# A change to a kernel

A Trainium2 kernel in Tile for eight cores. Each change is traced through the code before it is run; then its result is given, and at the end why.

## The inputs

From the reference program:

~~~python
kernel_name = 'mk_conv_attn_hybrid_d2_conv_nchw128_c48a10'
~~~

The reference program's inputs, by name, type and shape, before any split over the cores:

~~~text
x: bfloat16 [4, 128, 64, 64]
L0_conv_norm_w: bfloat16 [128]
L0_conv_norm_b: bfloat16 [128]
L0_conv_Wq: bfloat16 [128, 128]
L0_conv_bq: bfloat16 [128]
L0_conv_Wk: bfloat16 [128, 128]
L0_conv_bk: bfloat16 [128]
L0_conv_Wv: bfloat16 [128, 128]
L0_conv_bv: bfloat16 [128]
L0_conv_Wo: bfloat16 [128, 128]
L0_conv_bo: bfloat16 [128]
L1_attn_W_kv: bfloat16 [2048, 128]
L1_attn_q_proj: bfloat16 [8, 128]
L1_ffn_router_w: bfloat16 [128, 8]
L1_ffn_router_b: bfloat16 [8]
L1_ffn_expert_w: bfloat16 [8, 128, 128]
L1_ffn_expert_b: bfloat16 [8, 128]
~~~

## The kernel

This version passes the check below. Parts that the changes do not touch are left out, as marked.

~~~python
import contextlib
import ml_dtypes
import numpy as np
import concourse.bass as bass
from concourse import mybir
ACT = mybir.ActivationFunctionType
OP = mybir.AluOpType
AX = mybir.AxisListType
BF = mybir.dt.bfloat16
F32 = mybir.dt.float32
U32 = mybir.dt.uint32
I32 = mybir.dt.int32
GROUPS = [list(range(8))]
C = 128
GROUP_UNITS = [[0, 1, 2], [3]]
BIG = 1.0e30
PB = 9
LIMIT = -1.0
def input_shard_spec():
    return {"x": (("core_a", "core_b"), None, None, None)}
def const_tables():
    ident = np.eye(128, dtype=np.float32)
    gmat = np.kron(np.eye(32, dtype=np.float32), np.full((4, 4), 0.25, np.float32))
    hm = np.zeros((128, 8), np.float32)
    for j in range(4):
        for k in range(8):
            hm[32 * j + k, k] = 1.0
    first = np.ones((128, 128), np.float32)
    first[:, 0:96:12] = 0.0
    first[:, 96:128:4] = 0.0
    iota = np.tile(np.arange(8, dtype=np.float32), (128, 1))
    f = np.concatenate([ident, gmat, iota, first], axis=1)
    up = np.triu(np.ones((128, 128), np.float32))
    sel = np.zeros((128, 8, 128), np.float32)
    for e in range(8):
        sel[e, e, :] = 1.0
    b = np.concatenate([ident, up, 8.0 * up, np.full((128, 128), 8.0, np.float32), sel.reshape(128, 1024), hm], axis=1)
    pm = np.zeros((8, 128, 4, 8), np.float32)
    for p in range(8):
        for r in range(8):
            same = r // 2 == p // 2
            cur = same and p % 2 == 1 and r % 2 == 0
            pm[p, :, 0, r] = 1.0 if same else 0.0
            pm[p, :, 1, r] = 1.0 if cur else 0.0
            pm[p, :, 2, r] = 0.0 if same else -BIG
            pm[p, :, 3, r] = 0.0 if cur else -BIG
    return f, b.astype(ml_dtypes.bfloat16), pm.reshape(8 * 128, 32)
def kernel(tc, ins, outs):
# ... lines 49 to 56 left out
    with (
        tc.tile_pool(name="const", bufs=1) as cp,
        tc.tile_pool(name="work", bufs=2) as wp,
        tc.tile_pool(name="psum", bufs=1, space=bass.MemoryType.PSUM) as pp,
    ):
        main = contextlib.ExitStack()
        main.enter_context(tc.block(schedule_with_timeline_sim=True))
        def ps_w(dt=F32):
            return pp.tile([128, 512], dt, name="w", tag="w", bufs=2)
        def ps_s():
            return pp.tile([128, 2, 512], F32, name="s", tag="s", bufs=2)
        def ps_o(k, dt=F32):
            return pp.tile([128, 512], dt, name="o%d" % k, tag="o%d" % k, bufs=1)
        xk = cp.tile([128, 4096], BF, name="xk")
        xq = cp.tile([128, 2048], BF, name="xq")
        for i in range(4):
            nc.sync.dma_start(xk[:, i * 1024:(i + 1) * 1024], x[:, i * 1024:(i + 1) * 1024])
        wq, wk, wv, wo = [cp.tile([128, 128], BF, name=n) for n in ("wq", "wk", "wv", "wo")]
        for t, n in ((wq, "Wq"), (wk, "Wk"), (wv, "Wv"), (wo, "Wo")):
            nc.scalar.dma_start(t[:], ins["L0_conv_" + n][:, :])
        ft = cp.tile([128, 392], F32, name="ft")
        bt = cp.tile([128, 4 * 128 + 1024 + 8], BF, name="bt")
        nc.scalar.dma_start(bt[:, 0:128], btab_d[:, 0:128])
        nc.scalar.dma_start(ft[:], ftab_d[:, :])
        idf, gmat, iota, first = ft[:, 0:128], ft[:, 128:256], ft[:, 256:264], ft[:, 264:392]
        idb, triu, tri8, ones8 = (bt[:, 128 * i:128 * i + 128] for i in range(4))
        sel = bt[:, 512:1536].rearrange("p (e f) -> p e f", e=8)
        hmask = bt[:, 1536:1544]
        vecs_b = cp.tile([128, 8], BF, name="vecs_b")
        cols = ("norm_w", "norm_b", "bq", "bv")
        for i, n in enumerate(cols):
            nc.sync.dma_start(vecs_b[:, i:i + 1], ins["L0_conv_" + n].rearrange("(p o) -> p o", o=1))
        bo_r = cp.tile([1, 128], BF, name="bo_r")
        nc.sync.dma_start(bo_r[:], ins["L0_conv_bo"].rearrange("(o p) -> o p", o=1))
        nc.sync.dma_start(xq[:, 0:512], x[:, bass.ds((pid % 2) * 1536, 512)])
        nc.sync.dma_start(bt[:, 128:1544], btab_d[:, 128:1544])
        nc.sync.dma_start(xq[:, 512:1536], x[:, bass.ds((pid % 2) * 1536 + 512, 1024)])
        nc.sync.dma_start(xq[:, 1536:2048], x[:, bass.ds((pid % 2) * 512 + 3072, 512)])
        pm = cp.tile([128, 4, 8], F32, name="pm")
        nc.sync.dma_start(pm[:].rearrange("p a b -> p (a b)"), ptab_d[bass.ds(pid * 128, 128), :])
        wkv = wp.tile([128, 8, 2, 128], BF, name="wkv", tag="ks", bufs=3)
        nc.sync.dma_start(wkv[:], ins["L1_attn_W_kv"].rearrange("(h d k) c -> d h k c", h=8, k=2))
        qp = cp.tile([8, 128], BF, name="qp")
        nc.sync.dma_start(qp[:], ins["L1_attn_q_proj"][:, :])
        rw_b = cp.tile([128, 8], BF, name="rw_b")
        nc.sync.dma_start(rw_b[:], ins["L1_ffn_router_w"][:, :])
        rb_b = cp.tile([128, 8], BF, name="rb_b")
        nc.sync.dma_start(rb_b[:], ins["L1_ffn_router_b"].rearrange("(o e) -> o e", o=1).broadcast_to([128, 8]))
        ew = cp.tile([128, 8, 128], BF, name="ew")
        nc.sync.dma_start(ew[:], ins["L1_ffn_expert_w"].rearrange("e d c -> d e c"))
        eb = cp.tile([8, 128], BF, name="eb")
        nc.sync.dma_start(eb[:], ins["L1_ffn_expert_b"][:, :])
        nhalf = cp.tile([128, 4], F32, name="nhalf")
        nc.vector.memset(nhalf[:], -0.5)
        ones1 = cp.tile([1, 128], BF, name="ones1")
        nc.vector.memset(ones1[:], 1.0)
        vecs = cp.tile([128, 8], F32, name="vecs")
        nc.vector.tensor_copy(vecs[:, 0:4], vecs_b[:, 0:4])
        nw, nb_ = vecs[:, 0:1], vecs[:, 1:2]
        zero = cp.tile([128, 640], BF, name="zero")
# ... lines 117 to 121 left out
        wT = cp.tile([128, 3, 128], BF, name="wT")
        tp = ps_w(BF)
        for i, w in enumerate((wq, wk, wv)):
            nc.tensor.transpose(tp[:, i * 128:(i + 1) * 128], w[:], idb)
        nc.scalar.copy(wT[:].rearrange("p a b -> p (a b)"), tp[:, 0:384])
        SC = 128.0 ** -0.5
        mp = ps_w()
        nc.tensor.matmul(mp[:, 0:128], lhsT=wT[:, 0, :], rhs=wT[:, 1, :], start=True, stop=True)
        nc.tensor.matmul(mp[:, 128:256], lhsT=wT[:, 2, :], rhs=wo[:], start=True, stop=True)
        msb = cp.tile([128, 128], F32, name="msb")
        wvo = cp.tile([128, 128], F32, name="wvo")
        nc.scalar.copy(msb[:], mp[:, 0:128])
        nc.scalar.copy(wvo[:], mp[:, 128:256])
        st = cp.tile([128, 8, 6], F32, name="st")
        for i in range(8):
            nc.vector.bn_stats(st[:, i, :], xk[:, i * 512:(i + 1) * 512])
        mv = cp.tile([128, 2], F32, name="mv")
        nc.vector.bn_aggr(mv[:], st[:].rearrange("p a b -> p (a b)"))
        m2 = cp.tile([128, 2], F32, name="m2")
        nc.vector.tensor_copy(m2[:, 0:1], mv[:, 0:1])
        nc.vector.scalar_tensor_tensor(out=m2[:, 1:2], in0=mv[:, 0:1], scalar=mv[:, 0:1], in1=mv[:, 1:2], op0=OP.mult, op1=OP.add)
        gps = ps_w()
        nc.tensor.matmul(gps[:, 0:2], lhsT=gmat, rhs=m2[:], start=True, stop=True)
        gs = cp.tile([128, 8], F32, name="gs")
        nc.vector.tensor_copy(gs[:, 0:2], gps[:, 0:2])
        nc.vector.tensor_tensor(out=gs[:, 2:3], in0=gs[:, 0:1], in1=gs[:, 0:1], op=OP.mult)
        nc.vector.scalar_tensor_tensor(out=gs[:, 3:4], in0=gs[:, 1:2], scalar=1e-5, in1=gs[:, 2:3], op0=OP.add, op1=OP.subtract)
        nc.gpsimd.tensor_tensor(out=gs[:, 4:5], in0=gs[:, 3:4], in1=nhalf[:, 0:1], op=OP.pow)
        av = cp.tile([128, 4], F32, name="av")
        nc.vector.tensor_tensor(out=av[:, 0:1], in0=gs[:, 4:5], in1=nw, op=OP.mult)
        nc.vector.tensor_tensor(out=av[:, 1:2], in0=gs[:, 0:1], in1=av[:, 0:1], op=OP.mult)
        nc.vector.tensor_tensor(out=av[:, 2:3], in0=nb_, in1=av[:, 1:2], op=OP.subtract)
        a_c, b_c = av[:, 0:1], av[:, 2:3]
        ga = cp.tile([128, 128], BF, name="ga")
        va = cp.tile([128, 128], BF, name="va")
        nc.vector.tensor_scalar(out=ga[:], in0=msb[:], scalar1=a_c, scalar2=SC, op0=OP.mult, op1=OP.mult)
        nc.vector.tensor_scalar(out=va[:], in0=wvo[:], scalar1=a_c, scalar2=None, op0=OP.mult)
        bb = cp.tile([128, 128], F32, name="bb")
        nc.vector.tensor_copy(bb[:], b_c.broadcast_to([128, 128]))
        bvb = cp.tile([128, 128], BF, name="bvb")
        nc.vector.tensor_copy(bvb[:], vecs_b[:, 3:4].broadcast_to([128, 128]))
        cps = ps_w()
        nc.tensor.matmul(cps[:, 0:128], lhsT=bb[:], rhs=wvo[:], start=True, stop=False)
        nc.tensor.matmul(cps[:, 0:128], lhsT=bvb[:], rhs=wo[:], start=False, stop=False)
        nc.tensor.matmul(cps[:, 0:128], lhsT=ones1[:], rhs=bo_r[:], start=False, stop=True)
        nc.tensor.matmul(cps[:, 128:129], lhsT=msb[:], rhs=b_c, start=True, stop=False)
        nc.tensor.matmul(cps[:, 128:129], lhsT=wT[:, 1, :], rhs=vecs_b[:, 2:3], start=False, stop=True)
        crow = cp.tile([128, 128], F32, name="crow")
        nc.vector.tensor_copy(crow[:], cps[:, 0:128])
        qb = cp.tile([128, 1], F32, name="qb")
        nc.vector.tensor_scalar(out=qb[:], in0=cps[:, 128:129], scalar1=a_c, scalar2=SC, op0=OP.mult, op1=OP.mult)
        qt = cp.tile([128, 2048], BF, name="qt")
        def make_q(i):
            p = ps_w()
            nc.tensor.matmul(p[:], lhsT=ga[:], rhs=xq[:, i * 512:(i + 1) * 512], start=True, stop=True)
            nc.vector.tensor_scalar(out=qt[:, i * 512:(i + 1) * 512], in0=p[:], scalar1=a_c, scalar2=qb[:], op0=OP.mult, op1=OP.add)
        va_all = cp.tile([128, 32, 130], BF, name="va_all")
        nc.gpsimd.memset(va_all[:, :, 128:129], 1.0)
        def make_v(g):
            p = ps_w()
            for k in range(4):
                nc.tensor.matmul(p[:, k * 128:(k + 1) * 128], lhsT=xk[:, (4 * g + k) * 128:(4 * g + k + 1) * 128], rhs=va[:], start=True, stop=True)
            nc.vector.tensor_tensor(
                out=va_all[:, 4 * g:4 * g + 4, 0:128], in0=p[:].rearrange("p (a b) -> p a b", a=4),
                in1=crow[:].unsqueeze(1).broadcast_to([128, 4, 128]), op=OP.add,
            )
        onec = cp.tile([128, 1], BF, name="onec")
        nc.vector.memset(onec[:], 1.0)
        oner = cp.tile([1, 128], F32, name="oner")
        nc.vector.memset(oner[:], 1.0)
        kn = cp.tile([1, 2], F32, name="kn")
        unsafe = cp.tile([128, 4], F32, name="unsafe")
        def ps_g(k):
            return ps_o(k) if early[0] else ps_w()
        early = [True]
        def col_max(parts, dst):
            n = 4 * len(parts)
            pk = ps_g(0)
            for i, part in enumerate(parts):
                for c in range(4):
                    q = 4 * i + c
                    nc.tensor.matmul(pk[:, q:q + 1], lhsT=part[:, c * 128:(c + 1) * 128], rhs=onec[:], start=True, stop=True)
            m = wp.tile([128, 1], F32, name="cm")
            nc.vector.tensor_reduce(out=m[:], in_=pk[:, 0:n], axis=AX.X, op=OP.max)
            pr = ps_g(1)
            nc.tensor.transpose(pr[0:1, 0:128], m[:], idf)
            nc.vector.tensor_reduce(out=dst, in_=pr[0:1, 0:128], axis=AX.X, op=OP.max)
        def key_norms():
            parts = []
            for i in range(8):
                sq = wp.tile([128, 2, 512], BF, name="sq", tag="p", bufs=PB)
                nc.scalar.activation(sq[:, 0, :], xk[:, i * 512:(i + 1) * 512], ACT.Square)
                parts.append(sq[:, 0, :])
            col_max(parts, kn[:, 0:1])
        def guard(u):
            q = qt[:, u * 512:(u + 1) * 512]
            sq = wp.tile([128, 2, 512], BF, name="sq", tag="p", bufs=PB)
            nc.vector.tensor_tensor(out=sq[:, 0, :], in0=q, in1=q, op=OP.mult)
            qn = wp.tile([1, 2], F32, name="qn")
            col_max([sq[:, 0, :]], qn[:, 0:1])
            nc.vector.tensor_scalar(out=qn[:, 1:2], in0=qn[:, 0:1], scalar1=kn[:, 0:1], scalar2=LIMIT, op0=OP.mult, op1=OP.is_le)
            pb = ps_g(0)
            nc.tensor.matmul(pb[:, 0:1], lhsT=oner[:], rhs=qn[:, 1:2], start=True, stop=True)
            sf = wp.tile([128, 1], F32, name="sf")
            nc.vector.tensor_copy(sf[:], pb[:, 0:1])
            nc.vector.tensor_scalar(out=q, in0=q, scalar1=sf[:], scalar2=None, op0=OP.mult)
            nc.vector.tensor_scalar(out=unsafe[:, u:u + 1], in0=sf[:], scalar1=-1.0, scalar2=1.0, op0=OP.mult, op1=OP.add)
        make_q(0)
        key_norms()
        guard(0)
        early[0] = False
        xqT = cp.tile([128, 16, 128], BF, name="xqT")
        def make_xt(i):
            p = ps_w(BF)
            for k in range(4):
                nc.tensor.transpose(p[:, k * 128:(k + 1) * 128], xq[:, (4 * i + k) * 128:(4 * i + k + 1) * 128], idb)
            nc.vector.tensor_copy(xqT[:, 4 * i:4 * i + 4, :].rearrange("p a b -> p (a b)"), p[:])
        wkT = cp.tile([128, 8, 128], BF, name="wkT")
        wvT = cp.tile([128, 8, 128], BF, name="wvT")
        qsel = cp.tile([128, 4, 8, 32], BF, name="qsel")
        rbf = cp.tile([128, 8], F32, name="rbf")
        rwf = cp.tile([128, 8], F32, name="rwf")
        nc.gpsimd.memset(qsel[:], 0.0)
        def setup_rest():
            for k in range(1, 4):
                make_q(k)
                yield
                guard(k)
                yield
            for k in range(4):
                make_xt(k)
                yield
            for kv, dst in ((0, wkT), (1, wvT)):
                for g in range(2):
                    p = ps_w(BF)
                    for k in range(4):
                        nc.tensor.transpose(p[:, k * 128:(k + 1) * 128], wkv[:, 4 * g + k, kv, :], idb)
                    nc.vector.tensor_scalar(out=dst[:, 4 * g:4 * g + 4, :].rearrange("p a b -> p (a b)"), in0=p[:], scalar1=0.5, scalar2=None, op0=OP.mult)
                    yield
            p = ps_w(BF)
            nc.tensor.transpose(p[:, 0:8], qp[:], idb[0:8, 0:8])
            for u in range(4):
                for i in range(2):
                    nc.vector.tensor_scalar(
                        out=qsel[:, u].rearrange("p (j i) m -> p j i m", i=2)[:, :, i, 2 * (u % 3) + i],
                        in0=p[:, 0:8].rearrange("p (j i) -> p j i", i=2)[:, :, i], scalar1=1.0, scalar2=None, op0=OP.mult,
                    )
            nc.vector.tensor_copy(rbf[:], rb_b[:])
            nc.vector.tensor_copy(rwf[:], rw_b[:])
        r0s = [cp.tile([128, 4, 4, 32], BF, name="r0_%d" % g) for g in range(2)]
        w0s = [cp.tile([128, 4 * len(us), 4, 32], BF, name="w0_%d" % g) for g, us in enumerate(GROUP_UNITS)]
        ptall = cp.tile([128, 16, 128], BF, name="ptall")
        mv2 = cp.tile([128, 16, 2], F32, name="mv2")
        ve2 = cp.tile([128, 16], F32, name="ve2")
        rs2 = cp.tile([128, 16], F32, name="rs2")
        t2bs = {}
        for t in r0s + w0s + [ptall]:
            nc.gpsimd.memset(t[:], 0.0)
        ssbs = [cp.tile([128, 512], F32, name="ssb%d" % g) for g in range(2)]
        ebase = cp.tile([128, 4], F32, name="ebase")
        nc.vector.memset(ebase[:], float(np.e))
        one1 = cp.tile([1, 1], F32, name="one1")
        nc.vector.memset(one1[:], 1.0)
        t1 = cp.tile([128, 16, 128], F32, name="t1")
        kss = {}
        vs = cp.tile([128, 16, 1024], BF, name="vs")
        zT1 = cp.tile([128, 4, 512], BF, name="zT1")
        def ln_stats(t, tag):
            s6 = wp.tile([128, 4, 6], F32, name="s6" + tag)
            mvt = wp.tile([128, 4, 2], F32, name="mv" + tag)
            for c in range(4):
                nc.vector.bn_stats(s6[:, c, :], t[:, c, :])
            for c in range(4):
                nc.vector.bn_aggr(mvt[:, c, :], s6[:, c, :])
            ve = wp.tile([128, 4], F32, name="ve" + tag)
            nc.vector.tensor_scalar(out=ve[:], in0=mvt[:, :, 1], scalar1=1e-5, scalar2=None, op0=OP.add)
            rs = wp.tile([128, 4], F32, name="rs" + tag)
            nc.gpsimd.tensor_tensor(out=rs[:], in0=ve[:], in1=nhalf[:], op=OP.pow)
            return mvt, rs
        def ln_apply(t, z, mvt, rs):
            for c in range(4):
                nc.vector.tensor_scalar(
                    out=z[:, c, :], in0=t[:, c, :], scalar1=mvt[:, c, 0:1], scalar2=rs[:, c:c + 1], op0=OP.subtract, op1=OP.mult,
                )
        def bcast_all(dst, src):
            with tc.collective(replica_groups=GROUPS, shared_outs=[dst], sems=1) as cc:
                (rv,) = cc.sems
                cc.remote_dma_broadcast_einops(dst, src, remote_sem=rv, repeat="R p f -> S p R f")
                cc.wait_inc(rv, 16, acquire=[dst])
        def front(item, p):
            kind, u, idx = item
            if kind == "k":
                nc.tensor.matmul(p, lhsT=wkT[:, idx, :], rhs=zT1[:, u, :], start=True, stop=True)
            else:
                c, g = idx // 2, idx % 2
                nc.tensor.matmul(p, lhsT=zT1[:, u, c * 128:(c + 1) * 128], rhs=wvT[:, 4 * g:4 * g + 4, :].rearrange("p a b -> p (a b)"), start=True, stop=True)
        def back(item, p):
            kind, u, idx = item
            th = wp.tile([128, 512], F32, name="th", tag="th", bufs=2)
            nc.scalar.activation(th[:], p, ACT.Tanh)
            if kind == "k":
                dst = kss[u][:, idx, :]
            else:
                dst = vs[:, 4 * u + idx // 2, (idx % 2) * 512:(idx % 2) * 512 + 512]
            nc.vector.scalar_tensor_tensor(out=dst, in0=th[:], scalar=1.0, in1=p, op0=OP.add, op1=OP.mult)
        oacc = {}
        def post1(u):
            t = t1[:, 4 * u:4 * u + 4]
            for a in range(2):
                o = oacc.pop((u, a))[:].rearrange("p (b f) -> p b f", b=2)
                rinv = wp.tile([128, 2], F32, name="rinv")
                nc.vector.reciprocal(out=rinv[:], in_=o[:, :, 128])
                for b in range(2):
                    c = 2 * a + b
                    nc.vector.scalar_tensor_tensor(
                        out=t[:, c, :], in0=o[:, b, 0:128], scalar=rinv[:, b:b + 1], in1=xqT[:, 4 * u + c, :], op0=OP.mult, op1=OP.add,
                    )
            yield
            mv1, rs1 = ln_stats(t, "a")
            yield
            yield
            z = wp.tile([128, 4, 128], BF, name="z1")
            ln_apply(t, z, mv1, rs1)
            yield
            pz = ps_w(BF) if u < 3 else ps_o(1, BF)
            for c in range(4):
                nc.tensor.transpose(pz[:, c * 128:(c + 1) * 128], z[:, c, :], idb)
            nc.vector.tensor_copy(zT1[:, u, :], pz[:])
            yield
            kss[u] = wp.tile([128, 8, 512], BF, name="ks", tag="ks", bufs=3)
            if u == 3:
                hold[0] = True
                yield from wide(3, "k")
                hold[0] = False
                scores(3, ps_w())
                yield
                yield from wide(3, "v")
                return
            items = [("k", u, h) for h in range(8)] + [("v", u, q) for q in range(8 if u < 2 else 0)]
            prev = None
            sc = 0
            for it in items + [None]:
                p = None
                if it is not None:
                    p = ps_w()
                    front(it, p[:])
                if prev is not None:
                    back(prev[0], prev[1][:])
                prev = (it, p)
                sc += 1
                if sc == (11 if u < 2 else 9):
                    scores(u, ps_w())
                yield
            if u == 2:
                while not staged[0]:
                    yield
                yield from wide(2, "v")
        hold, staged, vdone = [False], [False], set()
        def wide(u, kind):
            prev = None
            for k in (0, 2, 4, 6, None):
                p = None
                if k is not None:
                    p = ps_s()
                    for d in range(2):
                        front((kind, u, k + d), p[:, d, :])
                if prev is not None:
                    if kind == "k":
                        dst = kss[u][:, prev[0]:prev[0] + 2, :].rearrange("p a b -> p (a b)")
                    else:
                        dst = vs[:, 4 * u + prev[0] // 2, :]
                    nc.scalar.activation(dst, prev[1][:].rearrange("p a b -> p (a b)"), ACT.Silu, scale=2.0)
                prev = (k, p)
                if k is None and kind == "v":
                    vdone.add(u)
                if kind == "v" or k == 6:
                    yield
        def scores(u, sp):
# ... lines 400 to 407 left out
            if u % 3 == 0:
                nc.vector.tensor_copy(ssb[:], sp[:])
            else:
                nc.vector.tensor_tensor(out=ssb[:], in0=sp[:], in1=ssb[:], op=OP.add)
            if u == GROUP_UNITS[g][-1]:
                mloc = wp.tile([128, 1], F32, name="mloc")
                nc.vector.tensor_reduce(out=mloc[:], in_=ssb[:], axis=AX.X, op=OP.max)
                mall = wp.tile([128, 8, 1], F32, name="mall")
                bcast_all(mall[:], mloc[:])
                maxes[g] = (mloc, mall)
        maxes, ready = {}, {}
        flag = cp.tile([1, 1], F32, name="flag")
        flag_i = cp.tile([1, 1], I32, name="flag_i")
        run = {}
        def heads(g):
# ... lines 423 to 428 left out
            mm = wp.tile([128, 2, 8], F32, name="mm")
            nc.vector.tensor_tensor(out=mm[:], in0=pm[:, 2:4, :], in1=mall[:].rearrange("p r o -> p o r").broadcast_to([128, 2, 8]), op=OP.add)
            mx = wp.tile([128, 2], F32, name="mx")
# ... lines 432 to 436 left out
            row = wp.tile([1, 384], F32, name="row")
            nc.vector.tensor_copy(row[:], px[0:1, 0:384])
            yield
            mp = wp.tile([1, 4, 16, 2], F32, name="mp")
# ... lines 441 to 443 left out
            if g == 0:
                mtot = cp.tile([1, 4, 2], F32, name="mtot")
# ... lines 446 to 453 left out
            mprev = wp.tile([128, 1], F32, name="mprev")
            nc.vector.tensor_copy(mprev[:], py[:, 0:1])
            yield
            mcum = wp.tile([128, 512], F32, name="mcum", tag="f", bufs=4)
            nc.vector.tensor_tensor_scan(out=mcum[:], data0=ssb[:], data1=ssb[:], initial=mprev[:], op0=OP.max, op1=OP.max)
            df = wp.tile([128, 512], F32, name="df", tag="f", bufs=4)
            nc.vector.tensor_tensor(out=df[:], in0=ssb[:], in1=mcum[:], op=OP.subtract)
            yield
            e = cp.tile([128, 512], BF, name="e%d" % g)
# ... lines 463 to 467 left out
            eT = cp.tile([128, 8, nu, 4], BF, name="eT%d" % g)
# ... lines 469 to 475 left out
            def prefix(src, row, tag):
                inc = wp.tile([128, 8, nch], F32, name="inc" + tag, tag="inc")
                tot = cp.tile([128, 8, nch], F32, name="tot%s%d" % (tag, g))
# ... lines 479 to 482 left out
                msg = wp.tile([128, 9], F32, name="msg", tag="msg")
                nc.vector.tensor_copy(msg[:, 0:8], inc[:, :, nch - 1])
                nc.vector.tensor_reduce(out=msg[:, 8:9], in_=unsafe[:], axis=AX.X, op=OP.add)
                ball = wp.tile([128, 8, 9], F32, name="ball" + tag)
# ... lines 487 to 492 left out
            def pred(ball, tag):
                o = wp.tile([128, 2, 8], F32, name="pred" + tag)
                for row in ((0, 1) if g == 0 else (1,)):
                    tmp = wp.tile([128, 8, 8], F32, name="wtmp", tag="wtmp")
                    nc.vector.tensor_tensor(out=tmp[:], in0=ball[:, :, 0:8], in1=pm[:, row, :].unsqueeze(2).broadcast_to([128, 8, 8]), op=OP.mult)
                    nc.vector.tensor_reduce(out=o[:, row], in_=tmp[:].rearrange("p r f -> p f r"), axis=AX.X, op=OP.add)
                if g == 0:
                    keep = cp.tile([128, 8], F32, name="keep" + tag)
# ... lines 501 to 509 left out
            uf = wp.tile([128, 8, nch], F32, name="uf", tag="uf")
# ... lines 511 to 523 left out
            rf = wp.tile([128, 8, nu, 4], F32, name="rf", tag="rf")
# ... lines 525 to 534 left out
            rsum = cp.tile([128, 512], BF, name="rsum%d" % g)
# ... lines 536 to 545 left out
            wT_ = cp.tile([128, nch, 128], BF, name="wT_%d" % g)
# ... lines 547 to 552 left out
            ready[g] = (e, rsum, wT_)
        def warm(dst, n=1):
            for _ in range(n):
                nc.tensor.matmul(dst, lhsT=zero[:, 0:128], rhs=zero[:, 128:128 + dst.shape[-1]], start=False, stop=False, skip_group_check=True)
        def attn(units):
# ... lines 558 to 560 left out
            def masks(u):
                rbd = wp.tile([128, 2, 512], BF, name="rbd")
                for k in range(2):
                    q = 2 * (u % 3) + k
                    nc.vector.tensor_scalar(out=rbd[:, k], in0=rsum[:], scalar1=hmask[:, q:q + 1], scalar2=None, op0=OP.mult)
                rbds[u] = rbd
            def outer(n, u, c, j):
# ... lines 568 to 576 left out
                am = wp.tile([128, 2, 4, 128], BF, name="am", tag="p", bufs=PB)
                amr = wp.tile([128, 2, 2, 256], BF, name="amr", tag="p", bufs=PB)
# ... lines 579 to 584 left out
            def weigh():
# ... lines 586 to 596 left out
                if c0 == 2 and j == 2:
                    t = t1[:, 4 * u:4 * u + 4]
                    nc.vector.tensor_tensor(out=t, in0=po[:].rearrange("p (c f) -> p c f", c=4), in1=t, op=OP.add)
                    t2b = wp.tile([128, 4, 128], BF, name="t2b", bufs=4)
                    nc.gpsimd.tensor_copy(t2b[:].rearrange("p a b -> p (a b)"), t.rearrange("p a b -> p (a b)"))
                    t2bs[u] = t2b
                    s6 = wp.tile([128, 4, 6], F32, name="s6b")
# ... lines 604 to 625 left out
        def prep(u):
            yield
            z = wp.tile([128, 4, 128], F32, name="z2", tag="f", bufs=4)
            nb2 = wp.tile([128, 4], F32, name="nb2")
# ... lines 630 to 640 left out
            zTf = wp.tile([128, 512], F32, name="zTf", tag="f", bufs=4)
            nc.scalar.copy(zTf[:], pz[:])
            zT = wp.tile([128, 512], BF, name="z2T", bufs=4)
# ... lines 644 to 649 left out
            lg = wp.tile([128, 4, 8], F32, name="lg")
            nc.vector.tensor_tensor(out=lg[:], in0=pl[:, 0:32].rearrange("p (c e) -> p c e", c=4), in1=rbf[:].unsqueeze(1).broadcast_to([128, 4, 8]), op=OP.add)
            mx = wp.tile([128, 4, 8], F32, name="mx8")
            ix = wp.tile([128, 4, 8], U32, name="ix8")
            for c in range(4):
                nc.vector.max(out=mx[:, c, :], in_=lg[:, c, :])
            d = wp.tile([128, 4], F32, name="d12")
            nc.vector.tensor_tensor(out=d[:], in0=mx[:, :, 1], in1=mx[:, :, 0], op=OP.subtract)
            ed = wp.tile([128, 4], F32, name="ed")
# ... lines 659 to 661 left out
            ixf = wp.tile([128, 4, 2], F32, name="ixf")
            nc.vector.tensor_copy(ixf[:], ix[:, :, 0:2])
            oh = wp.tile([128, 2, 4, 8], F32, name="oh")
            for k in range(2):
                nc.vector.tensor_tensor(out=oh[:, k], in0=iota.unsqueeze(1).broadcast_to([128, 4, 8]), in1=ixf[:, :, k:k + 1].broadcast_to([128, 4, 8]), op=OP.is_equal)
            yield
            g = wp.tile([128, 4, 2], F32, name="g12")
            sd = wp.tile([128, 4], F32, name="sd")
            nc.vector.tensor_scalar(out=sd[:], in0=ed[:], scalar1=1.0, scalar2=None, op0=OP.add)
            nc.vector.reciprocal(out=g[:, :, 0], in_=sd[:])
            nc.vector.tensor_tensor(out=g[:, :, 1], in0=g[:, :, 0], in1=ed[:], op=OP.mult)
            for k in range(2):
                nc.vector.tensor_tensor(out=oh[:, k], in0=oh[:, k], in1=g[:, :, k:k + 1].broadcast_to([128, 4, 8]), op=OP.mult)
            nc.vector.tensor_tensor(out=ptall[:, 4 * u:4 * u + 4, 0:8], in0=oh[:, 0], in1=oh[:, 1], op=OP.add)
            yield
            pq = ps_w(BF)
            for c in range(4):
                nc.tensor.transpose(pq[:, c * 128:(c + 1) * 128], ptall[:, 4 * u + c, :], idb)
            pT = wp.tile([128, 512], BF, name="pT")
            nc.scalar.copy(pT[:], pq[:])
            pTs[u] = pT
        def experts():
            pend, pfs = [], {}
            def begin(u):
                pf = ps_o(1)
                pfs[u] = pf
                nc.tensor.matmul(pf[:], lhsT=eb[:], rhs=pTs[u][0:8, :], start=True, stop=False)
                for c in range(4):
                    nc.tensor.matmul(pf[:, c * 128:(c + 1) * 128], lhsT=t2bs[u][:, c, :], rhs=idb, start=False, stop=False)
            def gate(n, u, e_):
                pb = ps_s()
                for k in range(2):
                    nc.tensor.matmul(pb[:, k, :], lhsT=sel[:, e_ + k, :], rhs=pTs[u][:], start=True, stop=True)
                xe = wp.tile([128, 2, 512], BF, name="xe", tag="p", bufs=PB)
                src = pb
                if n % 4:
                    src = wp.tile([128, 2, 512], BF, name="gb", tag="p", bufs=PB)
                    nc.scalar.copy(src[:].rearrange("p a b -> p (a b)"), pb[:].rearrange("p a b -> p (a b)"))
                nc.vector.tensor_tensor(out=xe[:], in0=src[:], in1=zTs[u][:].unsqueeze(1).broadcast_to([128, 2, 512]), op=OP.mult)
                pend.append((u, e_, xe))
            def expert():
                u, e_, xe = pend.pop(0)
                if e_ == 0:
                    begin(u)
                pf = pfs[u]
                for k in range(2):
                    nc.tensor.matmul(pf[:], lhsT=ew[:, e_ + k, :], rhs=xe[:, k, :], start=False, stop=e_ + k == 7)
                if e_ == 6:
                    ob = wp.tile([128, 512], BF, name="ob")
                    nc.scalar.copy(ob[:], pf[:])
                    oall = wp.tile([128, 8, 512], BF, name="oall", tag="ks", bufs=3)
                    bcast_all(oall[:], ob[:])
                    for r in range(8):
                        t0 = (r % 2) * 1536 + u * 512 if u < 3 else 3072 + (r % 2) * 512
                        nc.sync.dma_start(out[:, r // 2, t0:t0 + 512], oall[:, r, :])
            n = 0
            for u in range(4):
# ... lines 719 to 722 left out
                for e_ in range(0, 8, 2):
# ... lines 724 to 726 left out
                    n += 1
                    if len(pend) > 2:
                        expert()
                    yield
            while pend:
                expert()
                yield
        s_tiles, av_queue, active = {}, [], []
        def emit_s(t):
            if t < 64:
                u, g = t // 16, t % 16
                s = ps_s()
                for k in range(2):
                    kt = 2 * g + k
                    nc.tensor.matmul(s[:, k, :], lhsT=xk[:, kt * 128:(kt + 1) * 128], rhs=qt[:, u * 512:(u + 1) * 512], start=True, stop=True)
                s_tiles[t] = s
        def emit_exp(t):
            p = wp.tile([128, 2, 512], BF, name="p", tag="p", bufs=PB)
            nc.scalar.activation(p[:].rearrange("p a b -> p (a b)"), s_tiles.pop(t)[:].rearrange("p a b -> p (a b)"), ACT.Exp)
            av_queue.append((t, p))
        def emit_av():
            t, p = av_queue.pop(0)
            u, g = t // 16, t % 16
            for c in range(4):
                if g == 0 and c % 2 == 0:
                    oacc[(u, c // 2)] = ps_o(c // 2)
                o = oacc[(u, c // 2)]
                for k in range(2):
                    kt = 2 * g + k
                    nc.tensor.matmul(
                        o[:, (c % 2) * 256:(c % 2) * 256 + 129], lhsT=p[:, k, c * 128:(c + 1) * 128], rhs=va_all[:, kt, 0:129],
                        start=kt == 0 and c % 2 == 0, stop=kt == 31, skip_group_check=True,
                    )
            if g == 15:
                active.append(post1(u))
                advance()
        def advance():
            for g in list(active):
                if next(g, "done") == "done":
                    active.remove(g)
        def drain():
            while active:
                advance()
        def group(g):
            while g not in maxes:
                yield
            yield
            yield
            yield from heads(g)
        def stream():
            for g in range(2):
                while g not in ready:
                    yield
                yield from attn(GROUP_UNITS[g])
        emit_s(0)
        active.append(setup_rest())
        active.append(group(0))
        for t in range(64):
            emit_s(t + 1)
            emit_exp(t)
            lag = 6 if t < 8 else 4 if t < 10 else 2
            if t < 8:
                make_v(t)
            while len(av_queue) > (lag if t < 63 else 0):
                emit_av()
            if t >= 8:
                advance()
            if 52 <= t < 63:
                advance()
        staged[0] = True
        active.insert(0, active.pop())
        active.append(group(1))
        prio = set(active)
        active.append(stream())
        active.append(experts())
        while active:
            for g in list(active):
                for _ in range(2 if g in prio else 1):
                    if g in active and next(g, "done") == "done":
                        active.remove(g)
        main.close()
        def slow_stage1(u):
            make_q(u)
            nm = wp.tile([2, 512], BF, name="nm")
            pn = ps_w()
            for c in range(4):
                m8 = wp.tile([128, 8], F32, name="m8")
                for i in range(8):
                    p = ps_s()
                    nc.tensor.matmul(p[:, 0, :], lhsT=qt[:, u * 512 + c * 128:u * 512 + (c + 1) * 128], rhs=xk[:, i * 512:(i + 1) * 512], start=True, stop=True)
                    nc.vector.tensor_reduce(out=m8[:, i:i + 1], in_=p[:, 0, :], axis=AX.X, op=OP.max)
                hl = wp.tile([128, 3], F32, name="hl")
                nc.vector.tensor_reduce(out=hl[:, 2:3], in_=m8[:], axis=AX.X, op=OP.max)
                nc.vector.tensor_scalar(out=hl[:, 2:3], in0=hl[:, 2:3], scalar1=-1.0, scalar2=None, op0=OP.mult)
                hb = wp.tile([128, 1], BF, name="hb")
                nc.vector.tensor_copy(hb[:], hl[:, 2:3])
                nc.vector.tensor_copy(hl[:, 0:1], hb[:])
                nc.vector.tensor_tensor(out=hl[:, 1:2], in0=hl[:, 2:3], in1=hl[:, 0:1], op=OP.subtract)
                nc.tensor.transpose(pn[0:2, c * 128:(c + 1) * 128], hl[:, 0:2], idf)
            nc.vector.tensor_copy(nm[:], pn[0:2, :])
            for t in range(16 * u, 16 * u + 16):
                s = ps_s()
                for k in range(2):
                    kt = 2 * (t % 16) + k
                    nc.tensor.matmul(s[:, k, :], lhsT=xk[:, kt * 128:(kt + 1) * 128], rhs=qt[:, u * 512:(u + 1) * 512], start=True, stop=False)
                    nc.tensor.matmul(s[:, k, :], lhsT=ones2[:], rhs=nm[:], start=False, stop=True)
                s_tiles[t] = s
                emit_exp(t)
                emit_av()
        ones2 = cp.tile([2, 128], BF, name="ones2")
        nc.vector.memset(ones2[:], 1.0)
        vdone.clear()
        for state in (ready, maxes, pTs, zTs, t2bs, kss, run):
            state.clear()
        redo = nc.values_load(flag_i[0:1, 0:1], min_val=0, max_val=32)
        with tc.If(redo > 0):
            for u in range(4):
                slow_stage1(u)
                drain()
# ... lines 846 to 855 left out
~~~

## The check

Each version is built for the chip and then run in the instruction-level simulator with its race detector on. The run must end, and the outputs must be finite and agree with the reference within bounds. A version can fail by a data race, a semaphore race, a deadlock, NaN or inf, wrong values, a read of memory that it has not written, or a refusal by the build. The simulator fills memory that was never written with NaN and refuses most reads of bytes that still belong to an earlier tile. Tile gives a tile its slot at its first write; tiles of one tag take their slots in the order in which the code first writes them, while other ready work may be reordered; a deadlock over slots is found when the kernel is built.

## Change 1, to the kernel above

~~~diff
--- before.py
+++ after.py
@@ -15,7 +15,7 @@
 GROUP_UNITS = [[0, 1, 2], [3]]
 BIG = 1.0e30
 PB = 9
-LIMIT = -1.0
+LIMIT = 3500.0
 def input_shard_spec():
     return {"x": (("core_a", "core_b"), None, None, None)}
 def const_tables():
@@ -156,20 +156,11 @@
         va = cp.tile([128, 128], BF, name="va")
         nc.vector.tensor_scalar(out=ga[:], in0=msb[:], scalar1=a_c, scalar2=SC, op0=OP.mult, op1=OP.mult)
         nc.vector.tensor_scalar(out=va[:], in0=wvo[:], scalar1=a_c, scalar2=None, op0=OP.mult)
-        bb = cp.tile([128, 128], F32, name="bb")
-        nc.vector.tensor_copy(bb[:], b_c.broadcast_to([128, 128]))
-        bvb = cp.tile([128, 128], BF, name="bvb")
-        nc.vector.tensor_copy(bvb[:], vecs_b[:, 3:4].broadcast_to([128, 128]))
-        cps = ps_w()
-        nc.tensor.matmul(cps[:, 0:128], lhsT=bb[:], rhs=wvo[:], start=True, stop=False)
-        nc.tensor.matmul(cps[:, 0:128], lhsT=bvb[:], rhs=wo[:], start=False, stop=False)
-        nc.tensor.matmul(cps[:, 0:128], lhsT=ones1[:], rhs=bo_r[:], start=False, stop=True)
-        nc.tensor.matmul(cps[:, 128:129], lhsT=msb[:], rhs=b_c, start=True, stop=False)
-        nc.tensor.matmul(cps[:, 128:129], lhsT=wT[:, 1, :], rhs=vecs_b[:, 2:3], start=False, stop=True)
-        crow = cp.tile([128, 128], F32, name="crow")
-        nc.vector.tensor_copy(crow[:], cps[:, 0:128])
+        qps = ps_w()
+        nc.tensor.matmul(qps[:, 0:1], lhsT=wT[:, 1, :], rhs=vecs_b[:, 2:3], start=True, stop=False)
+        nc.tensor.matmul(qps[:, 0:1], lhsT=msb[:], rhs=b_c, start=False, stop=True)
         qb = cp.tile([128, 1], F32, name="qb")
-        nc.vector.tensor_scalar(out=qb[:], in0=cps[:, 128:129], scalar1=a_c, scalar2=SC, op0=OP.mult, op1=OP.mult)
+        nc.vector.tensor_scalar(out=qb[:], in0=qps[:, 0:1], scalar1=a_c, scalar2=SC, op0=OP.mult, op1=OP.mult)
         qt = cp.tile([128, 2048], BF, name="qt")
         def make_q(i):
             p = ps_w()
@@ -181,61 +172,75 @@
             p = ps_w()
             for k in range(4):
                 nc.tensor.matmul(p[:, k * 128:(k + 1) * 128], lhsT=xk[:, (4 * g + k) * 128:(4 * g + k + 1) * 128], rhs=va[:], start=True, stop=True)
-            nc.vector.tensor_tensor(
-                out=va_all[:, 4 * g:4 * g + 4, 0:128], in0=p[:].rearrange("p (a b) -> p a b", a=4),
-                in1=crow[:].unsqueeze(1).broadcast_to([128, 4, 128]), op=OP.add,
-            )
+            copy = nc.scalar.copy if g < 3 else nc.vector.tensor_copy
+            copy(va_all[:, 4 * g:4 * g + 4, 0:128], p[:].rearrange("p (a b) -> p a b", a=4))
         onec = cp.tile([128, 1], BF, name="onec")
         nc.vector.memset(onec[:], 1.0)
-        oner = cp.tile([1, 128], F32, name="oner")
-        nc.vector.memset(oner[:], 1.0)
-        kn = cp.tile([1, 2], F32, name="kn")
+        onem = cp.tile([128, 128], BF, name="onem")
+        nc.vector.memset(onem[:], 1.0)
+        kn = cp.tile([128, 1], F32, name="kn")
         unsafe = cp.tile([128, 4], F32, name="unsafe")
+        sf0 = cp.tile([128, 1], F32, name="sf0")
+        early = [True]
         def ps_g(k):
             return ps_o(k) if early[0] else ps_w()
-        early = [True]
-        def col_max(parts, dst):
-            n = 4 * len(parts)
-            pk = ps_g(0)
-            for i, part in enumerate(parts):
-                for c in range(4):
-                    q = 4 * i + c
-                    nc.tensor.matmul(pk[:, q:q + 1], lhsT=part[:, c * 128:(c + 1) * 128], rhs=onec[:], start=True, stop=True)
-            m = wp.tile([128, 1], F32, name="cm")
-            nc.vector.tensor_reduce(out=m[:], in_=pk[:, 0:n], axis=AX.X, op=OP.max)
-            pr = ps_g(1)
-            nc.tensor.transpose(pr[0:1, 0:128], m[:], idf)
-            nc.vector.tensor_reduce(out=dst, in_=pr[0:1, 0:128], axis=AX.X, op=OP.max)
         def key_norms():
             parts = []
             for i in range(8):
                 sq = wp.tile([128, 2, 512], BF, name="sq", tag="p", bufs=PB)
                 nc.scalar.activation(sq[:, 0, :], xk[:, i * 512:(i + 1) * 512], ACT.Square)
                 parts.append(sq[:, 0, :])
-            col_max(parts, kn[:, 0:1])
+            pk = ps_g(0)
+            for i, part in enumerate(parts):
+                for c in range(4):
+                    q = 4 * i + c
+                    nc.tensor.matmul(pk[:, q:q + 1], lhsT=part[:, c * 128:(c + 1) * 128], rhs=onec[:], start=True, stop=True)
+            m = cp.tile([128, 1], F32, name="kmax")
+            nc.vector.tensor_reduce(out=m[:], in_=pk[:, 0:32], axis=AX.X, op=OP.max)
+            mb = cp.tile([128, 128], F32, name="kmaxb")
+            nc.vector.tensor_copy(mb[:], m[:].broadcast_to([128, 128]))
+            pr = ps_g(1)
+            nc.tensor.matmul(pr[:, 0:128], lhsT=mb[:], rhs=idf, start=True, stop=True)
+            nc.vector.tensor_reduce(out=kn[:], in_=pr[:, 0:128], axis=AX.X, op=OP.max)
         def guard(u):
             q = qt[:, u * 512:(u + 1) * 512]
             sq = wp.tile([128, 2, 512], BF, name="sq", tag="p", bufs=PB)
             nc.vector.tensor_tensor(out=sq[:, 0, :], in0=q, in1=q, op=OP.mult)
-            qn = wp.tile([1, 2], F32, name="qn")
-            col_max([sq[:, 0, :]], qn[:, 0:1])
-            nc.vector.tensor_scalar(out=qn[:, 1:2], in0=qn[:, 0:1], scalar1=kn[:, 0:1], scalar2=LIMIT, op0=OP.mult, op1=OP.is_le)
-            pb = ps_g(0)
-            nc.tensor.matmul(pb[:, 0:1], lhsT=oner[:], rhs=qn[:, 1:2], start=True, stop=True)
-            sf = wp.tile([128, 1], F32, name="sf")
-            nc.vector.tensor_copy(sf[:], pb[:, 0:1])
-            nc.vector.tensor_scalar(out=q, in0=q, scalar1=sf[:], scalar2=None, op0=OP.mult)
+            pk = ps_g(0)
+            nc.tensor.matmul(pk[:], lhsT=onem[:], rhs=sq[:, 0, :], start=True, stop=True)
+            qn = wp.tile([128, 1], F32, name="qn")
+            nc.vector.tensor_reduce(out=qn[:], in_=pk[:], axis=AX.X, op=OP.max)
+            sf = sf0 if u == 0 else wp.tile([128, 1], F32, name="sf")
+            nc.vector.tensor_scalar(out=sf[:], in0=qn[:], scalar1=kn[:], scalar2=LIMIT, op0=OP.mult, op1=OP.is_le)
+            if u:
+                nc.vector.tensor_scalar(out=q, in0=q, scalar1=sf[:], scalar2=None, op0=OP.mult)
             nc.vector.tensor_scalar(out=unsafe[:, u:u + 1], in0=sf[:], scalar1=-1.0, scalar2=1.0, op0=OP.mult, op1=OP.add)
         make_q(0)
         key_norms()
         guard(0)
         early[0] = False
-        xqT = cp.tile([128, 16, 128], BF, name="xqT")
+        for g in range(3):
+            make_v(g)
+        crow = cp.tile([128, 128], F32, name="crow")
+        def make_crow():
+            bb = cp.tile([128, 128], F32, name="bb")
+            nc.vector.tensor_copy(bb[:], b_c.broadcast_to([128, 128]))
+            bvb = cp.tile([128, 128], BF, name="bvb")
+            nc.vector.tensor_copy(bvb[:], vecs_b[:, 3:4].broadcast_to([128, 128]))
+            cps = ps_w()
+            nc.tensor.matmul(cps[:, 0:128], lhsT=bb[:], rhs=wvo[:], start=True, stop=False)
+            nc.tensor.matmul(cps[:, 0:128], lhsT=bvb[:], rhs=wo[:], start=False, stop=False)
+            nc.tensor.matmul(cps[:, 0:128], lhsT=ones1[:], rhs=bo_r[:], start=False, stop=True)
+            nc.vector.tensor_copy(crow[:], cps[:, 0:128])
+        t1 = cp.tile([128, 16, 128], F32, name="t1")
         def make_xt(i):
             p = ps_w(BF)
             for k in range(4):
                 nc.tensor.transpose(p[:, k * 128:(k + 1) * 128], xq[:, (4 * i + k) * 128:(4 * i + k + 1) * 128], idb)
-            nc.vector.tensor_copy(xqT[:, 4 * i:4 * i + 4, :].rearrange("p a b -> p (a b)"), p[:])
+            nc.vector.tensor_tensor(
+                out=t1[:, 4 * i:4 * i + 4, :], in0=p[:].rearrange("p (a b) -> p a b", a=4),
+                in1=crow[:].unsqueeze(1).broadcast_to([128, 4, 128]), op=OP.add,
+            )
         wkT = cp.tile([128, 8, 128], BF, name="wkT")
         wvT = cp.tile([128, 8, 128], BF, name="wvT")
         qsel = cp.tile([128, 4, 8, 32], BF, name="qsel")
@@ -243,6 +248,8 @@
         rwf = cp.tile([128, 8], F32, name="rwf")
         nc.gpsimd.memset(qsel[:], 0.0)
         def setup_rest():
+            make_crow()
+            yield
             for k in range(1, 4):
                 make_q(k)
                 yield
@@ -282,7 +289,6 @@
         nc.vector.memset(ebase[:], float(np.e))
         one1 = cp.tile([1, 1], F32, name="one1")
         nc.vector.memset(one1[:], 1.0)
-        t1 = cp.tile([128, 16, 128], F32, name="t1")
         kss = {}
         vs = cp.tile([128, 16, 1024], BF, name="vs")
         zT1 = cp.tile([128, 4, 512], BF, name="zT1")
@@ -334,7 +340,7 @@
                 for b in range(2):
                     c = 2 * a + b
                     nc.vector.scalar_tensor_tensor(
-                        out=t[:, c, :], in0=o[:, b, 0:128], scalar=rinv[:, b:b + 1], in1=xqT[:, 4 * u + c, :], op0=OP.mult, op1=OP.add,
+                        out=t[:, c, :], in0=o[:, b, 0:128], scalar=rinv[:, b:b + 1], in1=t[:, c, :], op0=OP.mult, op1=OP.add,
                     )
             yield
             mv1, rs1 = ln_stats(t, "a")
@@ -731,7 +737,7 @@
             while pend:
                 expert()
                 yield
-        s_tiles, av_queue, active = {}, [], []
+        s_tiles, av_queue, active, fast = {}, [], [], [True]
         def emit_s(t):
             if t < 64:
                 u, g = t // 16, t % 16
@@ -742,7 +748,8 @@
                 s_tiles[t] = s
         def emit_exp(t):
             p = wp.tile([128, 2, 512], BF, name="p", tag="p", bufs=PB)
-            nc.scalar.activation(p[:].rearrange("p a b -> p (a b)"), s_tiles.pop(t)[:].rearrange("p a b -> p (a b)"), ACT.Exp)
+            scale = sf0[:] if fast[0] and t < 16 else 1.0
+            nc.scalar.activation(p[:].rearrange("p a b -> p (a b)"), s_tiles.pop(t)[:].rearrange("p a b -> p (a b)"), ACT.Exp, scale=scale)
             av_queue.append((t, p))
         def emit_av():
             t, p = av_queue.pop(0)
@@ -785,8 +792,8 @@
             emit_s(t + 1)
             emit_exp(t)
             lag = 6 if t < 8 else 4 if t < 10 else 2
-            if t < 8:
-                make_v(t)
+            if 3 <= t + 3 < 8:
+                make_v(t + 3)
             while len(av_queue) > (lag if t < 63 else 0):
                 emit_av()
             if t >= 8:
@@ -807,6 +814,7 @@
         main.close()
         def slow_stage1(u):
             make_q(u)
+            make_xt(u)
             nm = wp.tile([2, 512], BF, name="nm")
             pn = ps_w()
             for c in range(4):
@@ -836,6 +844,7 @@
         ones2 = cp.tile([2, 128], BF, name="ones2")
         nc.vector.memset(ones2[:], 1.0)
         vdone.clear()
+        fast[0] = False
         for state in (ready, maxes, pTs, zTs, t2bs, kss, run):
             state.clear()
         redo = nc.values_load(flag_i[0:1, 0:1], min_val=0, max_val=32)
~~~

### Trace

1. Hunks in order:
- `LIMIT` goes from -1.0 to 3500.0.
- `cps` splits: `qps[:, 0:1]` for `qb` stays, and the `crow` part leaves. One `w` slot is used.
- `make_v` stops adding `crow`. It copies PSUM to `va_all`, on ScalarE for g<3 and on VectorE after.
- `oner` is removed. `onem` [128,128] and `sf0` [128,1] are new, and `kn` becomes [128,1].
- `col_max` is dissolved into `key_norms` and `guard`, on tags `p`, `o0`, `o1` and `w`.
- `make_v(0..2)` moves ahead of the loop. `make_crow` is new, run first in `setup_rest`. `xqT` goes, and `make_xt` writes `t1`.
- `post1` takes `in1=t[:, c, :]`.
- `emit_exp` gets a `scale`, governed by `fast`.
- The loop calls `make_v(t + 3)`, `slow_stage1` calls `make_xt(u)`, and `fast[0] = False` comes after the main block.

2. `LIMIT`. With -1.0, a product of squared norms is never `is_le`, so `sf` = 0, `unsafe` = 1 and the `tc.If(redo > 0)` branch always ran. With 3500 a unit is safe when |q|²|k|² ≤ 3500, so |score| ≤ about 59. exp(59) is about 4e25, and 4096 such terms total about 2e29, below the fp32 and bf16 maximum. Whichever way the inputs fall, a path exists: main block alone, or redo. The computation of `flag_i` is left out and not guessed at. Does the main block now have to be numerically right, where it was overwritten before? Yes, so its values are followed below.

3. `qps`. First matmul `lhsT=wT[:, 1, :]`, `rhs=vecs_b[:, 2:3]`, start=True; second `lhsT=msb[:]`, `rhs=b_c`, start=False, stop=True. The order is swapped and the sum is the same. The Trainium skill's PSUM page says the first matmul of a group clears the bits of its bank; this group is alone in its slot, so nothing else loses bits. `tensor_scalar` reads column 0, which was written. Closed.

4. Value algebra without `crow` in V. Before: sum(p(v+crow))/sum(p) + x. Since the weights normalise to one, this equals sum(p v)/sum(p) + (x + crow). The denominator is still column 128, written by `nc.gpsimd.memset(va_all[:, :, 128:129], 1.0)`. `post1` adds `t1`, which holds x transposed plus `crow`. `crow[p, f]` is the same on each partition, because the `bb` and `bvb` columns are broadcast, and f is the channel in the transposed layout. The sums agree.

5. `make_v` schedule. Calls 0, 1, 2 come before the loop; then t=0 gives 3, t=1 gives 4, and t=4 gives 7. t=5 gives 8, which fails `< 8`. All eight groups are written once. `emit_av` for t=0 waits for the queue to exceed 6, at t=6, after all V. The copy has shape [128,4,128] on both sides; ScalarE and VectorE may both read PSUM and write SBUF. No gap.

6. `key_norms`. Eight `sq` tiles take 8 of 9 `p` slots, and `pk` is `o0`, with columns 0..31 each written by its own start/stop matmul. `mb[k, m] = m[k]`; `lhsT=mb, rhs=idf` gives out[m, n] = m[n], so every partition holds the full row of maxima and `kn` is the global maximum on all 128 partitions. `idf` is F32, as is `mb`. `pr` is [128,512] in `o1`, and only 0:128 is written and read.

7. `guard(0)`. `sq` takes the ninth `p` slot. `pk` on `o0` reuses that slot after the `kmax` reduce. `onem` (bf16 ones) times `sq` puts the column sums on every partition, and all 512 columns are written before `tensor_reduce` reads `pk[:]`. `sf` is [128,1] from `qn`, `kn[:]` and LIMIT, giving 1 or 0. Is `unsafe[:, 0:1]` still written? Yes, from `sf`. `early` is defined above `ps_g`, and every call follows that. The next user of `o0`, `oacc[(0,0)]` at t=6, comes after that reader, so the slot order has no cycle.

8. For u=0, q is no longer multiplied by `sf`. Instead Exp has `scale=sf0[:]` for t<16 in fast mode. ScalarE computes func(scale*in+bias), and the skill's page allows a per-partition [128,1] scale. All partitions of `sf0` agree, so scale 0 gives exp(0)=1 and scale 1 leaves the scores alone. `sf0` is written before `emit_exp(0)` in code order. For u=1..3, `if u:` still scales q in place.

9. `setup_rest` timing, since a new yield comes first. `advance` starts at t=8: step 1 crow, then q1 at t=9, guard1 at t=10, q2, g2, q3, g3 at t=14, and xt0 at t=15. `emit_s(16)` is issued at t=15 and reads `qt[:, 512:1024]`, finished at t=10. Closed. At t=16 comes xt1. At t=17 the queue holds 15, 16, 17, so `emit_av` for 15 appends `post1(0)` and calls `advance`, followed by the loop's own: xt2 and xt3 run. `post1(0)` reads `t1[:, 0:4]`, written at t=15 as xt0. No unwritten read.

10. Does the one-step delay push `wkT` or `wvT` past a reader? wkT halves: t=18, 19; wvT halves: t=20, 21; `qsel` fill at t=22. `post1(0)` runs sections 1 and 2 at t=17, an empty one at 18, z at 19, transposes at 20, and the first `front` "k" at 21, where idx 0 reads `wkT`, finished at 19. The "v" items begin at t=29. `scores` at the eleventh item is t=31, after `qsel`. The `ks` slot of `wkv` has its last read at t=21; `kss[0]` has another of the three slots. Later units run later, and xt1..xt3 are done by t=17.

11. `make_xt` operands: in0 is a bf16 PSUM tile, fully written by four 128-column transposes of unit step and even length. in1 is F32 SBUF `crow` broadcast, the output F32 SBUF. Only one PSUM input is used, as the skill's PSUM page requires of VectorE. `crow` is written in step 1 of `setup_rest`, before xt0. `post1` updates `t` with identical in1 and out patterns at [128,128]; elements coincide exactly, so no shifted overlap arises.

12. Does the redo path see stale `t1`? `attn` adds into `t1` in the main block, so `t1` is dirty by then. `slow_stage1` calls `make_xt(u)` before `drain()` runs `post1`, restoring x + `crow`. `crow`, `xq` and `idb` live in the bufs=1 pool. `fast[0] = False` precedes the calls, so `emit_exp` takes 1.0, and `make_q(u)` restores unscaled q for u=1..3. In the `w` tag the order is make_q, make_xt, `pn`; the first two are released by their readers. Closed.

13. `back` and `wide` agree in the main block: weights are scaled by 0.5, (tanh(y/2)+1)*y/2 equals silu(y), and `wide` uses Silu with scale 2. `back` and `wide` therefore compute the same function.

14. Space: `xqT` frees 4096 bytes; `onem` (256), `kmaxb` (512) and some small columns are added. PSUM tags are unchanged: 2+4+1+1 = 8 banks. Names `xqT`, `oner` and `col_max` have no remaining printed use. Parts of scores, heads, prefix, pred, outer, weigh, attn, prep and experts are left out, and nothing is inferred from them.

15. Weighing: no fault was met. The riskiest new access is `post1` reading `t1` as in1; it is closed by `make_xt(k)` at t=15 in the main block and by `make_xt(u)` in `slow_stage1`. The residual doubt is the main block's numerics, now possibly final, in the partly unseen bodies. The forecast is a pass.

Verdict before the run: it passes the check (chance of passing: 86 in 100).

### Result

The version passed the check.

## Why change 1 passed

A near version produced NaN or inf:

~~~text
concourse.bass_interp.WorkerFailure: Worker process crashed during simulation: 1 (exit code 1), 2 (exit code 1), 3 (exit code 1), 4 (exit code 1), 5 (exit code 1), 6 (exit code 1), 7 (exit code 1), 8 (exit code 1)
Worker 1 raised bass_rust.NonfiniteError: dt.float32@s_352_set:[[1024, 128], [1, 1024]]_acted has 64208 nonfinite elements, 48.98681640625%
(The other workers' errors are in this exception's `raised`, and on stderr.)
~~~

From that version to this one (the hunks that bear on the fault; 10 others are left out):

~~~diff
--- before.py
+++ after.py
@@ -16,5 +16,5 @@
 BIG = 1.0e30
 PB = 9
-LIMIT = -1.0
+LIMIT = 3500.0
 def input_shard_spec():
     return {"x": (("core_a", "core_b"), None, None, None)}
@@ -213,17 +191,28 @@
                 nc.scalar.activation(sq[:, 0, :], xk[:, i * 512:(i + 1) * 512], ACT.Square)
                 parts.append(sq[:, 0, :])
-            col_max(parts, kn[:, 0:1])
+            pk = ps_g(0)
+            for i, part in enumerate(parts):
+                for c in range(4):
+                    q = 4 * i + c
+                    nc.tensor.matmul(pk[:, q:q + 1], lhsT=part[:, c * 128:(c + 1) * 128], rhs=onec[:], start=True, stop=True)
+            m = cp.tile([128, 1], F32, name="kmax")
+            nc.vector.tensor_reduce(out=m[:], in_=pk[:, 0:32], axis=AX.X, op=OP.max)
+            mb = cp.tile([128, 128], F32, name="kmaxb")
+            nc.vector.tensor_copy(mb[:], m[:].broadcast_to([128, 128]))
+            pr = ps_g(1)
+            nc.tensor.matmul(pr[:, 0:128], lhsT=mb[:], rhs=idf, start=True, stop=True)
+            nc.vector.tensor_reduce(out=kn[:], in_=pr[:, 0:128], axis=AX.X, op=OP.max)
         def guard(u):
             q = qt[:, u * 512:(u + 1) * 512]
             sq = wp.tile([128, 2, 512], BF, name="sq", tag="p", bufs=PB)
             nc.vector.tensor_tensor(out=sq[:, 0, :], in0=q, in1=q, op=OP.mult)
-            qn = wp.tile([1, 2], F32, name="qn")
-            col_max([sq[:, 0, :]], qn[:, 0:1])
-            nc.vector.tensor_scalar(out=qn[:, 1:2], in0=qn[:, 0:1], scalar1=kn[:, 0:1], scalar2=LIMIT, op0=OP.mult, op1=OP.is_le)
-            pb = ps_g(0)
-            nc.tensor.matmul(pb[:, 0:1], lhsT=oner[:], rhs=qn[:, 1:2], start=True, stop=True)
-            sf = wp.tile([128, 1], F32, name="sf")
-            nc.vector.tensor_copy(sf[:], pb[:, 0:1])
-            nc.vector.tensor_scalar(out=q, in0=q, scalar1=1000.0, scalar2=None, op0=OP.mult)
+            pk = ps_g(0)
+            nc.tensor.matmul(pk[:], lhsT=onem[:], rhs=sq[:, 0, :], start=True, stop=True)
+            qn = wp.tile([128, 1], F32, name="qn")
+            nc.vector.tensor_reduce(out=qn[:], in_=pk[:], axis=AX.X, op=OP.max)
+            sf = sf0 if u == 0 else wp.tile([128, 1], F32, name="sf")
+            nc.vector.tensor_scalar(out=sf[:], in0=qn[:], scalar1=kn[:], scalar2=LIMIT, op0=OP.mult, op1=OP.is_le)
+            if u:
+                nc.vector.tensor_scalar(out=q, in0=q, scalar1=sf[:], scalar2=None, op0=OP.mult)
             nc.vector.tensor_scalar(out=unsafe[:, u:u + 1], in0=sf[:], scalar1=-1.0, scalar2=1.0, op0=OP.mult, op1=OP.add)
         make_q(0)
@@ -743,5 +749,6 @@
         def emit_exp(t):
             p = wp.tile([128, 2, 512], BF, name="p", tag="p", bufs=PB)
-            nc.scalar.activation(p[:].rearrange("p a b -> p (a b)"), s_tiles.pop(t)[:].rearrange("p a b -> p (a b)"), ACT.Exp)
+            scale = sf0[:] if fast[0] and t < 16 else 1.0
+            nc.scalar.activation(p[:].rearrange("p a b -> p (a b)"), s_tiles.pop(t)[:].rearrange("p a b -> p (a b)"), ACT.Exp, scale=scale)
             av_queue.append((t, p))
         def emit_av():
~~~

The place most exposed is the fast Exp, which subtracts no row maximum. `guard` protects it by comparing the largest squared query norm times the largest squared key norm with `LIMIT`. At 3500 a passing unit has |score| at most about 59.2. exp of that is about 5e25, and 4096 terms reach about 2e29, inside fp32 range.

A unit that fails gets `sf` 0. Units 1 to 3 apply it in place by `scalar1=sf[:]`. Unit 0 takes it as `scale=sf0[:]` in `emit_exp`, so its Exp returns 1. The ScalarE page's func(scale * in + bias) makes the two equivalent.

The near version had `scalar1=1000.0` there, and its `sf` never reached q. Every score grew a thousandfold, so those above about 0.089 pass the fp32 exp limit near 88.7. The message fits: 64208 of 128 × 1024 = 131072 elements, 48.99%, are nonfinite in an activation result of an `s` tile, as when roughly half the scores are positive. It names `s_352_set`, not a unit; the Exp on that tile is the likely instruction.

`crow` also moves safely: it is added through `t1`, which `make_xt` writes before `post1` reads it. The pass says nothing of the chip.

The trace in hindsight. Steps 2 and 8 decided it: the bound on the scores and `sf0` as Exp's scale.

Step 12 is false in "calls `make_xt(u)` before `drain()` runs `post1`": `post1` first runs inside `slow_stage1`, where `emit_av` does `active.append(post1(u))` and `advance()`; `make_xt(u)` still precedes that, so the conclusion stands.

Step 2's "the `tc.If(redo > 0)` branch always ran" is a guess, since the computation of `flag_i` is left out.

Recounted and right: first `emit_av` at t=6, xt0 at t=15, `post1(0)` at t=17, scores at t=31, eight PSUM banks. The result shows that the main block raised no NaN or inf on the inputs run. It settles the doubt over that block's values only if redo did not run there, which is not shown.

To carry over. When a change lets an exponential without maximum subtraction stand, check that its guard bounds every score and that the guard's factor reaches each unit, whether in the operand or in the activation's scale.
